# A change to a kernel

A Trainium2 kernel in raw Bass. Each change is traced through the code before it is run; then its result is given, and at the end why.

## The inputs

The reference program's inputs, by name, type and shape:

~~~text
x: float32 [4, 256, 256]
itok_BxS_13_99985: int32 [4, 256]
ctx_2048: float32 [4, 256, 256]
L0_attn_Wq: float32 [256, 256]
L0_attn_Wk: float32 [256, 256]
L0_attn_Wv: float32 [256, 256]
L0_attn_Wb: float32 [256, 16]
L0_attn_bb: float32 [16]
L0_attn_Wo: float32 [256, 256]
L0_ffn_router_weight: float32 [16, 256]
L0_ffn_router_bias: float32 [16]
L0_ffn_gate_up_proj: float32 [16, 256, 512]
L0_ffn_gate_up_proj_bias: float32 [16, 512]
L0_ffn_down_proj: float32 [16, 256, 256]
L0_ffn_down_proj_bias: float32 [16, 256]
L1_attn_wqkv: float32 [768, 256]
L1_attn_wg: float32 [256, 256]
L1_attn_wo: float32 [256, 256]
L1_attn_gn_weight: float32 [4]
L1_attn_gn_bias: float32 [4]
L1_xattn_w: float32 [256]
L1_xattn_u: float32 [256]
L1_ffn_sim_matrix: float32 [256, 32]
L1_ffn_gates: float32 [32]
L1_ffn_w_q: float32 [32, 64, 256]
L1_ffn_w_k: float32 [32, 64, 256]
L1_ffn_w_v: float32 [32, 64, 256]
L1_ffn_o_weights: float32 [32, 64, 256]
~~~

## The kernel

This version passes the check below. Parts that the changes do not touch are left out, as marked.

~~~python
from contextlib import ExitStack
import numpy as np
import concourse.bass as bass
from concourse import mybir
from concourse.alu_op_type import AluOpType as ALU
ACT = mybir.ActivationFunctionType
F32 = mybir.dt.float32
BF16 = mybir.dt.bfloat16
F32R = mybir.dt.float32r
I32 = mybir.dt.int32
AX = mybir.AxisListType.X
P = 128
NB, T, C = 4, 256, 256
TB = T // P
CC = C // P
H, D = 16, 16
NP = H // 2
Q = 32
# ... lines 19 to 24 left out
class Link:
    def __init__(self, eng, sem, per, it):
        self.eng, self.sem, self.per, self.it, self.n = eng, sem, per, it, 0
    def __call__(self, ins, behind=0):
        self.n += 1
        ins.then_inc(self.sem, 1)
        self.eng.wait_ge(self.sem, self.it * self.per + self.n - behind)
    def wait(self):
        self.eng.wait_ge(self.sem, self.it * self.per + self.n)
    def close(self):
        assert self.n == self.per, ("links", self.n, self.per)
def apart(eng, passed):
    eng.sem_inc(passed, 1)
def deferred(eng, stage, norm):
    stage(0, False)
    with eng.Fori(1, NB) as b:
        stage(b, True)
    norm(NB - 1)
def constants():
# ... lines 44 to 73 left out
    out["average"] = np.kron(np.eye(2, dtype=f32), np.full((64, 64), 1.0 / 64, f32))
# ... lines 75 to 80 left out
def build(nc, io, consts, out, debug=None):
    with ExitStack() as ctx:
        def sb(name, shape, dt=F32):
            return ctx.enter_context(nc.sbuf_tensor(name, shape, dt))
        ps = ctx.enter_context(nc.psum_tensor("ps", [P, 8 * 512], F32))
        def bank(n, k=1):
            return ps[:, 512 * n:512 * (n + k)]
        g = {
            "ident": sb("ident", [P, P]), "neg_half": sb("neg_half", [P, 8]),
            "xn": sb("xn", [P, NB, TB, C]), "xt": sb("xt", [P, CC, NB * T]),
            "ct": sb("ct", [P, NB, CC, T]),
        }
        g["passed"] = ctx.enter_context(nc.semaphore("passed"))
        g["ready"] = ctx.enter_context(nc.semaphore("ready"))
        g["norm_sems"] = [ctx.enter_context(nc.semaphore(f"norm_{n}")) for n in ("var_s", "rstd_s", "ys_s", "turn_s", "xt_s", "link_s")]
        def layer(run, stage):
            run(nc, io, consts, bank, g, out)
            if debug != stage or stage == "all":
                return True
            with nc.semaphore("finish") as finish, nc.Block() as block:
                @block.sync
                def _(sp):
                    sp.dma_start(out.rearrange("b (t p) c -> p b t c", p=P), g["xn"][:]).then_inc(finish, 16)
# ... lines 104 to 107 left out
        with ExitStack() as early:
# ... lines 109 to 111 left out
            with ExitStack() as later:
# ... lines 113 to 116 left out
                for run, stage in ((layer1_retention, "attn1"), (layer1_recurrence, "wkv"), (layer1_mixed_experts, "all")):
                    if not layer(run, stage):
# ... lines 119 to 122 left out
    def sem(name):
        return ctx.enter_context(nc.semaphore(f"{tag}_{name}"))
# ... lines 125 to 130 left out
def layer0_attention_in(nc, io, consts, bank, g, sb, sem, dram):
    ident, xn, xt, neg_half = (g[n] for n in ("ident", "xn", "xt", "neg_half"))
# ... lines 133 to 195 left out
    HG = H // NG
# ... lines 197 to 200 left out
    norm = Norm(nc, g, sb, bank(6), 0)
# ... lines 202 to 208 left out
    with nc.Block() as block:
        def run(**stages):
# ... lines 211 to 214 left out
            def beside_solve(i, stage, third):
                for name, *at in stage:
# ... lines 217 to 248 left out
            for stage in BESIDE_SOLVE[:SCORED]:
                beside_solve(0, stage, True)
# ... lines 251 to 366 left out
        def _(dve):
# ... lines 368 to 371 left out
            plink, flink, blink = (Link(dve, link, per, 0) for link, per in (
                (project_link, PROJECT_LINKS), (front_link, FRONT_LINKS), (back_link, BACK_LINKS)))
            def project(i, n):
                if n == 0:
                    if plink.n:
                        plink.close()
# ... lines 378 to 404 left out
            def turn(i, n):
                if n == 0:
                    if flink.n:
                        flink.close()
# ... lines 409 to 426 left out
            def residual(b, c):
                if c == 0:
                    if blink.n:
                        blink.close()
# ... lines 431 to 434 left out
                for gr in range(NG):
# ... lines 436 to 438 left out
                    gn = gain[rows, 1 - t, hs].rearrange("p (h a) -> p h a", a=1).broadcast_to([Q, HG, D])
                    blink(nc.vector.tensor_tensor(rhs[rows, hs, :], src, gn, ALU.mult))
                    nc.vector.tensor_tensor(rhs[rows, hs, :], rhs[rows, hs, :], v[rows, t, hs, :], ALU.add).then_inc(rhs_s, 1)
            def weigh(i):
# ... lines 443 to 445 left out
                flink(nc.vector.reciprocal(gtmp[:], gtmp[:]))
# ... lines 447 to 484 left out
            def outputs(b, n):
                if n == 1:
                    dve.wait_ge(ot_psum, b + 1)
                    ot = bank(6, 2).rearrange("p (t h d) -> p t h d", t=TB, h=H)
                    blink(nc.vector.reciprocal(rden[:], ot[:, :, :, D]))
# ... lines 490 to 498 left out
            plink.close()
            flink.close()
            blink.close()
# ... lines 502 to 694 left out
class Norm:
    def __init__(self, nc, g, sb, out_bank, before, links_before=None):
        self.nc, self.bank = nc, out_bank
        self.xn, self.xt, self.ident, self.neg_half, self.passed = (g[n] for n in ("xn", "xt", "ident", "neg_half", "passed"))
        self.y, self.ys = sb("y", [P, TB, C]), sb("ys", [P, TB, C])
        self.stats, self.mv, self.rstd = sb("stats", [P, TB, 6]), sb("mv", [P, TB, 2]), sb("rstd", [P, TB])
        self.var_s, self.rstd_s, self.ys_s, self.turn_s, self.xt_s, self.link_s = g["norm_sems"]
        self.before = NB * before
# ... lines 703 to 722 left out
def norm_measure(norm, dve, b):
    nc = norm.nc
    link = Link(dve, norm.link_s, 3, norm.links_before + b)
    for t in range(TB):
        st = nc.vector.bn_stats(norm.stats[:, t, :], norm.y[:, t, :])
    link(st)
# ... lines 729 to 731 left out
    link(ag)
# ... lines 733 to 740 left out
def norm_keep(norm, dve, b):
    dve.wait_ge(norm.ys_s, b + (norm.before + 1))
    apart(dve, norm.passed)
    norm.nc.vector.tensor_copy(norm.xn[:, b], norm.ys[:]).then_inc(norm.link_s, 1)
    dve.wait_ge(norm.link_s, (b + (norm.links_before + 1)) * 3)
# ... lines 746 to 748 left out
def layer0_experts_by_token_in(nc, io, bank, g, sb, sem, dram):
    E, VOCAB = NB, 12500
    SHARE = VOCAB // E
    ident, xn, xt, ct = (g[n] for n in ("ident", "xn", "xt", "ct"))
# ... lines 753 to 759 left out
    norm = Norm(nc, g, sb, bank(6), 1)
    ctx_in, ids_in, ct_psum, ct_s, mask_s = (sem(n) for n in ("ctx_in", "ids_in", "ct_psum", "ct_s", "mask_s"))
    z_psum, z_s, sz_s, hid_s, y_psum, y_s = (sem(n) for n in ("z_psum", "z_s", "sz_s", "hid_s", "y_psum", "y_s"))
    with nc.Block() as block:
# ... lines 764 to 769 left out
        def _(act):
# ... lines 771 to 773 left out
            def stage(b, before):
                for e in range(E):
                    act.wait_ge(z_s, b * E + e + 1 + E)
                    nc.scalar.activation(sz[:, e], z[:, e], ACT.Silu).then_inc(sz_s, 1)
                    if before and e == E - 1:
                        norm.scalar(act, b - 1)
            deferred(act, stage, lambda b: norm.scalar(act, b))
        @block.vector
        def _(dve):
# ... lines 783 to 794 left out
            dve.sem_inc(y_s, 1)
            def stage(b, before):
                def keep(e):
                    dve.wait_ge(z_psum, b * E + e + 1)
                    m = mask[:, e:e + 1, bass.ds(b * T, T)].broadcast_to([P, 2, T])
                    nc.vector.tensor_tensor(z[:, e].rearrange("p (f t) -> p f t", f=2), bank(e).rearrange("p (f t) -> p f t", f=2),
                                            m, ALU.mult).then_inc(z_s, 1)
                def gate(e):
                    dve.wait_ge(sz_s, b * E + e + 1)
                    dve.wait_ge(y_psum, b + 1)
                    nc.vector.tensor_tensor(hid[:, e].rearrange("p f t -> p (f t)"), sz[:, e], z[:, e], ALU.mult).then_inc(hid_s, 1)
                if before:
                    norm_measure(norm, dve, b - 1)
                keep(0)
                if before:
                    norm_scale(norm, dve, b - 1)
                for e in range(1, E):
                    keep(e)
                    gate(e - 1)
                    if before and e == 1:
                        norm_keep(norm, dve, b - 1)
                gate(E - 1)
                dve.wait_ge(y_psum, b + 2)
                y2 = bank(4, 2).rearrange("p (t c) -> p t c", t=TB)[:, :, 0:C]
                nc.vector.tensor_tensor(norm.y[:], y2, xn[:, b], ALU.add).then_inc(y_s, 1)
                dve.wait_ge(y_s, b + 2)
            deferred(dve, stage, lambda b: norm.vector(dve, b))
# ... lines 822 to 826 left out
        def _(pe):
# ... lines 828 to 835 left out
            def stage(b, before):
                for e in range(E):
                    pe.wait_ge(z_s, b * E + e + 1)
                    for f in range(2):
                        for k in range(CC):
                            mm = nc.tensor.matmul(bank(e)[:, f * T:f * T + T], ct[:, e, k, f * P:f * P + P], xt[:, k, bass.ds(b * T, T)],
                                                  start=(k == 0), stop=(k == CC - 1))
                    mm.then_inc(z_psum, 1)
                if before:
                    norm.tensor(pe, b - 1)
                pe.wait_ge(y_s, b + 1)
                for e in range(E):
                    pe.wait_ge(hid_s, b * E + e + 1)
                    for t in range(TB):
                        for f in range(2):
                            mm = nc.tensor.matmul(bank(4 + t)[:, 0:C], hid[:, e, f, t * P:t * P + P], ct[:, e, f, :],
                                                  start=(e == 0 and f == 0), stop=(e == E - 1 and f == 1))
                mm.then_inc(y_psum, 1)
            deferred(pe, stage, lambda b: norm.tensor(pe, b))
# ... lines 855 to 876 left out
def layer0_experts_by_router_in(nc, io, consts, bank, g, sb, sem, dram):
# ... lines 878 to 880 left out
    ident, xn, xt, neg_half, passed = (g[n] for n in ("ident", "xn", "xt", "neg_half", "passed"))
# ... lines 882 to 897 left out
    norm = Norm(nc, g, sb, bank(6), 2)
    stats, mv, rstd = sb("norm_stats", [P, NT, 6]), sb("norm_mv", [P, NT, 2]), sb("norm_rstd", [P, NT])
    rt_psum, rt_s, lg_psum, score_s, st_psum, st_s, bd_psum = (
        sem(n) for n in ("rt_psum", "rt_s", "lg_psum", "score_s", "st_psum", "st_s", "bd_psum"))
    gate_psum, up_psum, gate_s, sig_s, gs_s, up_s, hid_s, down_psum, acc_s = (
        sem(n) for n in ("gate_psum", "up_psum", "gate_s", "sig_s", "gs_s", "up_s", "hid_s", "down_psum", "acc_s"))
    route_s, stage_s, link_s = sem("route_s"), sem("stage_s"), sem("link_s")
    x_high_s, x_rest_s, w_high_s, w_rest_s, hid_high_s, hid_rest_s = (
        sem(n) for n in ("x_high_s", "x_rest_s", "w_high_s", "w_rest_s", "hid_high_s", "hid_rest_s"))
# ... lines 907 to 921 left out
    with nc.Block() as block:
# ... lines 923 to 971 left out
        def _(dve):
# ... lines 973 to 1001 left out
            route(nc.vector.reciprocal(count[:], count[:]))
# ... lines 1003 to 1006 left out
            def stage(x, e):
                if type(x) is not int or x:
                    dve.wait_ge(acc_s, x * 4)
                apart(dve, passed)
                nc.vector.tensor_copy(score2[:, e:e + 1], score[:, bass.ds(x, 1), :])
                nc.vector.tensor_copy(bias2[:, e:e + 1], gubt[:, bass.ds(x, 1), :]).then_inc(stage_s, 1)
                dve.wait_ge(stage_s, x * 2 + 1)
                nc.vector.tensor_scalar(bias2[:, e, 2:4], bias2[:, e, 2:4], 1.0, None, ALU.add).then_inc(stage_s, 1)
            stage(0, 0)
            def expert(x, e, first, last):
# ... lines 1017 to 1057 left out
                if first:
                    dve.wait_ge(bd_psum, 1)
                    nc.vector.tensor_tensor(acc[:].rearrange("p b t c -> p (b t c)"), bank(4, 4),
                                            xn[:].rearrange("p b t c -> p (b t c)"), ALU.add).then_inc(acc_s, 4)
# ... lines 1062 to 1064 left out
                if not last:
                    stage(x + 1, 1 - e)
# ... lines 1067 to 1075 left out
            link = Link(dve, link_s, 2, 0)
# ... lines 1077 to 1079 left out
            link(st)
            for n in range(NT):
                ag = nc.vector.bn_aggr(mv[:, n], stats[:, n])
            link(ag)
            nc.vector.tensor_scalar(rstd[:], mv[:, :, 1], LN_EPS, None, ALU.add).then_inc(norm.var_s, NB)
            dve.wait_ge(norm.rstd_s, norm.before + NB)
            for b in range(NB):
                for t in range(TB):
                    n = TB * b + t
                    sc = nc.vector.tensor_scalar(xn[:, b, t], acc[:, b, t], mv[:, n, 0:1], rstd[:, n:n + 1], ALU.subtract, ALU.mult)
# ... lines 1090 to 1108 left out
        def _(pe):
# ... lines 1110 to 1136 left out
                def project(n):
                    half, w = n // 2, n % 2
                    part = slice(half * HT, half * HT + HT)
                    pe.wait_ge(up_s, x * UNITS + n + 1)
                    for kind, done in ((0, gate_psum), (1, up_psum)):
                        col = slice(kind * F + w * P, kind * F + w * P + P)
                        for k in range(CC):
                            for a, b in ((w_high, x_high), (w_high, x_rest), (w_rest, x_high)):
                                mm = nc.tensor.matmul(bank(2 * (n % 2) + kind), a[:, e, k, col], b[:, k, part],
                                                      start=(k == 0 and b is x_high and a is w_high),
                                                      stop=(k == CC - 1 and a is w_rest))
                        mm.then_inc(done, 1)
                def down(x, e, k):
                    if k == 0:
                        pe.wait_ge(w_rest_s, x * 3 + 3)
                    pe.wait_ge(acc_s, x * 4 + k + 1)
                    pe.wait_ge(hid_rest_s, x * UNITS + (4 if k < 2 else 6))
                    for t in (2 * k, 2 * k + 1):
                        for w in range(2):
                            for a, b in ((hid_high, w_high), (hid_high, w_rest), (hid_rest, w_high)):
                                mm = nc.tensor.matmul(bank(4 + k)[:, t % 2 * C:t % 2 * C + C], a[:, w, t * P:t * P + P],
                                                      b[:, e, 2, w * C:w * C + C], start=(w == 0 and a is hid_high and b is w_high),
                                                      stop=(w == 1 and a is hid_rest))
                    mm.then_inc(down_psum, 1)
                pe.wait_ge(w_rest_s, x * 3 + 2)
                project(0)
                if not first:
                    for k in range(4):
                        down(x - 1, 1 - e, k)
                for n in range(1, UNITS):
                    project(n)
                    if first and n == 1:
                        biases()
                if last:
                    for k in range(4):
                        down(x, e, k)
            each_expert(pe, expert)
            for b in range(NB):
                pe.wait_ge(norm.ys_s, norm.before + b + 1)
                for c in range(CC):
                    for t in range(TB):
                        mm = nc.tensor.transpose(bank(4 + b)[:, c * T + t * P:c * T + t * P + P], xn[:, b, t, c * P:c * P + P], ident[:])
                mm.then_inc(norm.turn_s, 1)
def retention_inputs(io, consts, sb, sem, dram):
    RH, RD = 4, 64
    n = {
        "w_nat": sb("w_nat", [P, 10, C]),
        "xpos": sb("xpos", [P, TB, 2, 2, RD // 2]),
        "decay": sb("decay", [P, RH, 3 * P]),
        "average": sb("average", [P, P]),
        "gnw": sb("gnw", [P, 2]), "gnb": sb("gnb", [P, 2]), "c_in": sem("c_in"),
    }
    def load(sp):
        c_in = n["c_in"]
        for rows, name in ((slice(0, 6), "L1_attn_wqkv"), (slice(6, 8), "L1_attn_wg"), (slice(8, 10), "L1_attn_wo")):
            sp.dma_start(n["w_nat"][:, rows], io[name].rearrange("(n p) c -> p n c", p=P)).then_inc(c_in, 16)
        for name in ("xpos", "decay", "average"):
            sp.dma_start(n[name][:], consts[name]).then_inc(c_in, 16)
        for dst, name in (("gnw", "L1_attn_gn_weight"), ("gnb", "L1_attn_gn_bias")):
            for half in range(2):
                src = io[name].rearrange("(a k two) -> a two k", a=1, two=2)[:, half, :]
                sp.dma_start(n[dst][RD * half:RD * half + RD, :], src.broadcast_to([RD, 2]), allow_slow_non_contiguous=True).then_inc(c_in, 16)
    return n, load
def layer1_retention(nc, io, consts, bank, g, out):
    with ExitStack() as ctx:
        layer1_retention_in(nc, io, consts, bank, g, *tools(nc, ctx, "l1r"))
def layer1_retention_in(nc, io, consts, bank, g, sb, sem, dram):
    RH, RD = 4, 64
    ROT = RD // 2
    ident, xn, xt, neg_half, passed = (g[n] for n in ("ident", "xn", "xt", "neg_half", "passed"))
    w_nat, xpos, decay, average, gnw, gnb, c_in = (g["retention"][0][n] for n in ("w_nat", "xpos", "decay", "average", "gnw", "gnb", "c_in"))
    w_t = sb("w_t", [P, 10, CC, P])
    xs_t = sb("xs_t", [P, CC, T])
    qk = sb("qk", [P, TB, 2, RH, RD])
    rot = sb("rot", [P, TB, 2, RH, ROT])
    v = sb("v", [P, TB, RH, RD])
    qk_t = sb("qk_t", [P, 2, 2, T])
    s_t = sb("s_t", [P, RH, 3 * P])
    st6, mom, tot = sb("st6", [P, 2, 6]), sb("mom", [P, 2, 2]), sb("tot", [P, 2, 2])
    msq, vr, aw, ab = (sb(n, [P, 2]) for n in ("msq", "vr", "aw", "ab"))
# ... lines 1217 to 1229 stand in the diff
            stage(b, True, True)
        stage(NB - 1, True, False)
        norm(NB - 1)
    with nc.Block() as block:
        @block.sync
        def _(sp):
            g["mixed"][1](sp)
        @block.scalar
        def _(act):
            for n in range(5):
                act.wait_ge(wt_psum, n + 1)
                nc.scalar.copy(w_t[:, 2 * n:2 * n + 2].rearrange("p n k c -> p (n k c)"), bank(n)).then_inc(wt_s, 1)
            nc.scalar.copy(xs_t[:], xt[:, :, 0:T]).then_inc(xs_s, 1)
            def stage(b, before, after):
                for t in range(TB):
                    act.wait_ge(qkv_psum, b * TB + t + 1)
                    src = bank(2 * t, 2)[:, 0:3 * C].rearrange("p (h x d) -> p x h d", h=RH, x=3)
                    nc.scalar.copy(v[:, t], src[:, 2])
                    nc.scalar.copy(qk[:, t, :, :, ROT:RD], src[:, 0:2, :, ROT:RD]).then_inc(v_s, 1)
                act.wait_ge(gmin_s, b + 1)
                nc.scalar.activation(ge[:], gd[:], ACT.Exp).then_inc(gexp_s, 1)
                act.wait_ge(qkt_psum, b + 1)
                nc.scalar.copy(qk_t[:].rearrange("p x k t -> p (x k t)"), bank(5, 2)).then_inc(qkt_s, 1)
                if after:
                    act.wait_ge(g_psum, b + 1)
                    apart(act, passed)
                    nc.scalar.copy(xs_t[:], xt[:, :, bass.ds((b + 1) * T, T)]).then_inc(xs_s, 1)
                if before:
                    norm.scalar(act, b - 1)
            staged(act, stage, lambda b: norm.scalar(act, b))
# ... lines 1260 to 1267 stand in the diff
                    for x in range(2):
                        tab = xpos[:, t, x:x + 1]
                        nc.vector.tensor_tensor(qk[:, t, x, :, 0:ROT], src[:, x], tab[:, :, 0, :].broadcast_to([P, RH, ROT]), ALU.mult)
                        pair = src[:, x].rearrange("p h (n two) -> p h n two", two=2)
                        dst = rot[:, t, x].rearrange("p h (n two) -> p h n two", two=2)
                        sin = tab[:, :, 1, :].rearrange("p a (n two) -> p a n two", two=2)
                        for one in range(2):
                            mul = nc.vector.tensor_tensor(dst[:, :, :, one], pair[:, :, :, 1 - one],
                                                          sin[:, :, :, one].broadcast_to([P, RH, ROT // 2]), ALU.mult)
# ... lines 1277 to 1282 stand in the diff
                nc.vector.tensor_scalar(gd[:], bank(4), 20.0, None, ALU.min).then_inc(gmin_s, 1)
                if before:
                    norm_scale(norm, dve, b - 1)
                for h in range(RH):
                    dve.wait_ge(sc_psum, b * RH + h + 1)
                    nc.vector.tensor_tensor(s_t[:, h], bank(h)[:, 0:3 * P], decay[:, h], ALU.mult).then_inc(st_s, 1)
                if before:
                    norm_keep(norm, dve, b - 1)
# ... lines 1291 to 1299 stand in the diff
                link(bs)
                apart(dve, norm.passed)
                for k in range(2):
                    ag = nc.vector.bn_aggr(mom[:, k], st6[:, k])
# ... lines 1304 to 1314 stand in the diff
                link(nc.vector.tensor_tensor(ab[:], gnb[:], ab[:], ALU.subtract))
                for k in range(2):
                    ts = nc.vector.tensor_scalar(ret[:, k], bank(5)[:, k * T:k * T + T], aw[:, k:k + 1], ab[:, k:k + 1], ALU.mult, ALU.add)
# ... lines 1318 to 1323 stand in the diff
                link.close()
            staged(dve, stage, lambda b: norm.vector(dve, b))
        @block.gpsimd
        def _(pool):
            def stage(b, before, after):
                if before:
                    norm.gpsimd(pool, b - 1)
                pool.wait_ge(gvar_s, b + 1)
                nc.gpsimd.tensor_tensor(vr[:], vr[:], neg_half[:, 0:2], ALU.pow).then_inc(gstd_s, 1)
            staged(pool, stage, lambda b: norm.gpsimd(pool, b))
        @block.tensor
        def _(pe):
            pe.wait_ge(c_in, 16 * 10)
            for n in range(10):
                for k in range(CC):
                    mm = nc.tensor.transpose(bank(n // 2)[:, (n % 2) * C + k * P:(n % 2) * C + k * P + P], w_nat[:, n, k * P:k * P + P], ident[:])
                if n % 2:
                    mm.then_inc(wt_psum, 1)
            pe.wait_ge(wt_s, 5)
            def project(b):
                pe.wait_ge(xs_s, b + 1)
                for t in range(TB):
                    for n0, n1 in ((0, 4), (4, 6)):
                        for k in range(CC):
                            mm = nc.tensor.matmul(bank(2 * t, 2)[:, n0 * P:n1 * P], xs_t[:, k, t * P:t * P + P], w_t[:, n0:n1, k, :],
                                                  start=(k == 0), stop=(k == CC - 1))
                    mm.then_inc(qkv_psum, 1)
            project(0)
            def stage(b, before, after):
                for n in range(2):
                    for k in range(CC):
                        mm = nc.tensor.matmul(bank(4)[:, n * T:n * T + T], w_t[:, 6 + n, k, :], xs_t[:, k, :], start=(k == 0), stop=(k == CC - 1))
                mm.then_inc(g_psum, 1)
                pe.wait_ge(rot_s, b + 1)
                for x in range(2):
                    for k in range(2):
                        for t in range(TB):
                            mm = nc.tensor.transpose(bank(5 + x)[:, k * T + t * P:k * T + t * P + P],
                                                     qk[:, t, x, 2 * k:2 * k + 2, :].rearrange("p h d -> p (h d)"), ident[:])
                mm.then_inc(qkt_psum, 1)
                pe.wait_ge(qkt_s, b + 1)
                for h in range(RH):
                    rows, k = slice(RD * (h % 2), RD * (h % 2) + RD), h // 2
                    nc.tensor.matmul(bank(h)[:, 0:T], qk_t[rows, 1, k, 0:P], qk_t[rows, 0, k, :], start=True, stop=True)
                    mm = nc.tensor.matmul(bank(h)[:, T:T + P], qk_t[rows, 1, k, P:T], qk_t[rows, 0, k, P:T], start=True, stop=True)
                    mm.then_inc(sc_psum, 1)
                for h in range(RH):
                    pe.wait_ge(st_s, b * RH + h + 1)
                    rows, k = slice(RD * (h % 2), RD * (h % 2) + RD), h // 2
                    dst = bank(5)[rows, k * T:k * T + T]
                    nc.tensor.matmul(dst, v[:, 0, h, :], s_t[:, h, 0:T], start=True, stop=False, tile_position=(0, RD * (h % 2)))
# ... lines 1375 to 1386 stand in the diff
                        mm = nc.tensor.matmul(bank(5)[:, t * C:t * C + C], ret[:, k, t * P:t * P + P], w_t[:, 8:10, k, :], start=(k == 0), stop=(k == 1))
                mm.then_inc(y_psum, 1)
            staged(pe, stage, lambda b: norm.tensor(pe, b))
def layer1_recurrence(nc, io, consts, bank, g, out):
    with ExitStack() as ctx:
        layer1_recurrence_in(nc, io, bank, g, *tools(nc, ctx, "l1w"))
def layer1_recurrence_in(nc, io, bank, g, sb, sem, dram):
    START = -1.0e38
    ident, xn, xt, ct = (g[n] for n in ("ident", "xn", "xt", "ct"))
    w, u = sb("w", [P, CC]), sb("u", [P, CC])
    o1, p1, q1 = (sb(n, [P, CC, T + 1]) for n in ("o1", "p1", "q1"))
    uk, top = sb("uk", [P, CC, T]), sb("top", [P, CC, T])
    e4 = sb("e4", [P, 4, CC, T])
    pv, ev = sb("pv", [P, CC, T]), sb("ev", [P, CC, T])
    num, dnm = sb("num", [P, CC, T]), sb("dnm", [P, CC, T])
    y_t = sb("y_t", [P, CC, T])
    norm = Norm(nc, g, sb, bank(6), 4, 3)
    c_in, set_s, uk_s, o_s, exps_s, exp_s, ev_s, pv_s, yt_s, y_psum, link_s = (
        sem(n) for n in ("c_in", "set_s", "uk_s", "o_s", "exps_s", "exp_s", "ev_s", "pv_s", "yt_s", "y_psum", "link_s"))
    LINKS = 10
    with nc.Block() as block:
        @block.sync
        def _(sp):
            with nc.allow_non_contiguous_dma("two short vectors"):
                sp.dma_start(w[:], io["L1_xattn_w"].rearrange("(k p) -> p k", p=P)).then_inc(c_in, 16)
                sp.dma_start(u[:], io["L1_xattn_u"].rearrange("(k p) -> p k", p=P)).then_inc(c_in, 16)
        @block.scalar
        def _(act):
            def stage(b, before):
                act.wait_ge(exps_s, b + 1)
                nc.scalar.activation(e4[:].rearrange("p n k t -> p (n k t)"), e4[:].rearrange("p n k t -> p (n k t)"), ACT.Exp).then_inc(exp_s, 1)
                if before:
                    norm.scalar(act, b - 1)
            deferred(act, stage, lambda b: norm.scalar(act, b))
        @block.vector
        def _(dve):
            nc.vector.memset(o1[:, :, 0:1], START).then_inc(set_s, 1)
            nc.vector.memset(p1[:, :, 0:1], 0.0).then_inc(set_s, 1)
            nc.vector.memset(q1[:, :, 0:1], 0.0).then_inc(set_s, 1)
            dve.wait_ge(set_s, 3)
            dve.wait_ge(c_in, 32)
            dve.sem_inc(yt_s, 1)
            def stage(b, before):
                link = Link(dve, link_s, LINKS, b)
                if before:
                    norm_measure(norm, dve, b - 1)
                kt = xt[:, :, bass.ds(b * T, T)]
                vt = ct[:, b]
                prior = o1[:, :, 0:T]
                for k in range(CC):
                    sc = nc.vector.tensor_tensor_scan(o1[:, k, 1:T + 1], w[:, k:k + 1].broadcast_to([P, T]), kt[:, k, :], START, ALU.add, ALU.max)
                link(sc)
                dve.wait_ge(uk_s, b + 1)
                link(nc.vector.tensor_tensor(top[:], prior, uk[:], ALU.max))
                nc.vector.tensor_tensor(e4[:, 0], prior, top[:], ALU.subtract)
                nc.vector.tensor_tensor(e4[:, 1], uk[:], top[:], ALU.subtract)
                for k in range(CC):
                    nc.vector.scalar_tensor_tensor(out=e4[:, 2, k], in0=o1[:, k, 0:T], scalar=w[:, k:k + 1], in1=o1[:, k, 1:T + 1],
                                                   op0=ALU.add, op1=ALU.subtract)
                nc.vector.tensor_tensor(e4[:, 3], kt, o1[:, :, 1:T + 1], ALU.subtract).then_inc(exps_s, 1)
                if before:
                    norm_scale(norm, dve, b - 1)
                    norm_keep(norm, dve, b - 1)
                dve.wait_ge(exp_s, b + 1)
                for k in range(CC):
                    sc = nc.vector.tensor_tensor_scan(q1[:, k, 1:T + 1], e4[:, 2, k], e4[:, 3, k], 0.0, ALU.mult, ALU.add)
                link(sc)
                link(nc.vector.tensor_tensor(dnm[:], e4[:, 0], q1[:, :, 0:T], ALU.mult))
                link(nc.vector.tensor_tensor(dnm[:], dnm[:], e4[:, 1], ALU.add))
                link(nc.vector.reciprocal(dnm[:], dnm[:]))
                dve.wait_ge(pv_s, b + 1)
                for k in range(CC):
                    sc = nc.vector.tensor_tensor_scan(p1[:, k, 1:T + 1], e4[:, 2, k], pv[:, k], 0.0, ALU.mult, ALU.add)
                link(sc)
                link(nc.vector.tensor_tensor(num[:], e4[:, 0], p1[:, :, 0:T], ALU.mult))
                dve.wait_ge(ev_s, b + 1)
                link(nc.vector.tensor_tensor(num[:], num[:], ev[:], ALU.add))
                nc.vector.tensor_tensor(y_t[:], num[:], dnm[:], ALU.mult).then_inc(yt_s, 1)
                dve.wait_ge(y_psum, b + 1)
                dve.wait_ge(yt_s, b + 2)
                link(nc.vector.tensor_tensor(norm.y[:].rearrange("p t c -> p (t c)"), bank(0), xn[:, b].rearrange("p t c -> p (t c)"), ALU.add))
                link.close()
            deferred(dve, stage, lambda b: norm.vector(dve, b))
        @block.gpsimd
        def _(pool):
            pool.wait_ge(c_in, 32)
            def stage(b, before):
                pool.wait_ge(yt_s, b + 1)
                ub = u[:].rearrange("p (k a) -> p k a", a=1).broadcast_to([P, CC, T])
                nc.gpsimd.tensor_tensor(uk[:], xt[:, :, bass.ds(b * T, T)], ub, ALU.add).then_inc(uk_s, 1)
                if before:
                    norm.gpsimd(pool, b - 1)
                pool.wait_ge(exp_s, b + 1)
                nc.gpsimd.tensor_tensor(pv[:], e4[:, 3], ct[:, b], ALU.mult).then_inc(pv_s, 1)
                nc.gpsimd.tensor_tensor(ev[:], e4[:, 1], ct[:, b], ALU.mult).then_inc(ev_s, 1)
            deferred(pool, stage, lambda b: norm.gpsimd(pool, b))
        @block.tensor
        def _(pe):
            def stage(b, before):
                if before:
                    norm.tensor(pe, b - 1)
                pe.wait_ge(yt_s, b + 2)
                for t in range(TB):
                    for k in range(CC):
                        mm = nc.tensor.transpose(bank(0)[:, t * C + k * P:t * C + k * P + P], y_t[:, k, t * P:t * P + P], ident[:])
                mm.then_inc(y_psum, 1)
            deferred(pe, stage, lambda b: norm.tensor(pe, b))
# ... lines 1494 to 1512 left out
def layer1_mixed_experts_in(nc, io, consts, bank, g, out, sb, sem, dram):
# ... lines 1514 to 1517 left out
    ident, xn, xt, neg_half = (g[n] for n in ("ident", "xn", "xt", "neg_half"))
# ... lines 1519 to 1534 left out
        sem(n) for n in ("mean_s", "aff_psum", "sq_s", "rn_s", "ex_s", "exx_s", "r_s", "rt_psum", "rt_s",
                         "rp_psum", "mix_s"))
    sum_psum, sum_s, m_psum, m_s, y_psum, var_s, rstd_s, fin_s, out_s, chain = (
        sem(n) for n in ("sum_psum", "sum_s", "m_psum", "m_s", "y_psum", "var_s", "rstd_s", "fin_s", "out_s", "chain"))
    with nc.Block() as block:
# ... lines 1540 to 1558 left out
        def _(dve):
# ... lines 1560 to 1593 left out
            step(nc.vector.reciprocal(one[:, 3:4], one[:, 2:3]))
# ... lines 1595 to 1605 left out
            for b in range(NB):
                dve.wait_ge(y_psum, b + 1)
                step(nc.vector.tensor_tensor(y[:, b].rearrange("p t c -> p (t c)"), bank(b), xn[:, b].rearrange("p t c -> p (t c)"), ALU.add))
# ... lines 1609 to 1680 left out
~~~

## The check

Each version is built for the chip and then run in the instruction-level simulator with its race detector on. The run must end, and the outputs must be finite and agree with the reference within bounds. A version can fail by a data race, a semaphore race, a deadlock, NaN or inf, wrong values, a read of memory that it has not written, or a refusal by the build. The simulator fills memory that was never written with NaN and refuses most reads of bytes that still belong to an earlier tile.

## Change 1, to the kernel above

~~~diff
--- before.py
+++ after.py
@@ -1217,13 +1217,13 @@
     ge, gn, gd = (sb(n, [P, 2 * T]) for n in ("ge", "gn", "gd"))
     ret = sb("ret", [P, 2, T])
     norm = Norm(nc, g, sb, bank(7), 3, 2)
-    wt_psum, wt_s = sem("wt_psum"), sem("wt_s")
+    wt_psum, wt_s, rot_link = sem("wt_psum"), sem("wt_s"), sem("rot_link")
     xs_s, qkv_psum, g_psum, v_s, rot_s, qkt_psum, qkt_s = (
         sem(n) for n in ("xs_s", "qkv_psum", "g_psum", "v_s", "rot_s", "qkt_psum", "qkt_s"))
     sc_psum, st_s, ret_psum, mom_s, tot_psum, gvar_s, gstd_s, gmin_s, gexp_s, ym_s, y_psum, link_s = (
         sem(n) for n in ("sc_psum", "st_s", "ret_psum", "mom_s", "tot_psum", "gvar_s", "gstd_s", "gmin_s", "gexp_s", "ym_s",
                          "y_psum", "link_s"))
-    LINKS = 17
+    LINKS = 15
     def staged(eng, stage, norm):
         stage(0, False, True)
         with eng.Fori(1, NB - 1) as b:
@@ -1260,8 +1260,8 @@
         @block.vector
         def _(dve):
             dve.wait_ge(c_in, 16 * 10)
-            def stage(b, before, after):
-                link = Link(dve, link_s, LINKS, b)
+            def rotate(b):
+                link = Link(dve, rot_link, 2, b)
                 for t in range(TB):
                     dve.wait_ge(v_s, b * TB + t + 1)
                     src = bank(2 * t, 2)[:, 0:3 * C].rearrange("p (h x d) -> p x h d", h=RH, x=3)[:, 0:2, :, 0:ROT]
@@ -1277,6 +1277,10 @@
                     link(mul)
                     add = nc.vector.tensor_tensor(qk[:, t, :, :, 0:ROT], qk[:, t, :, :, 0:ROT], rot[:, t], ALU.add)
                 add.then_inc(rot_s, 1)
+                link.close()
+            rotate(0)
+            def stage(b, before, after):
+                link = Link(dve, link_s, LINKS, b)
                 if before:
                     norm_measure(norm, dve, b - 1)
                 dve.wait_ge(g_psum, b + 1)
@@ -1291,9 +1295,6 @@
                 dve.wait_ge(gexp_s, b + 1)
                 link(nc.vector.scalar_tensor_tensor(out=gn[:], in0=ge[:], scalar=2.0, in1=ge[:], op0=ALU.add, op1=ALU.mult))
                 link(nc.vector.tensor_scalar(gd[:], gn[:], 2.0, None, ALU.add))
-                link(nc.vector.reciprocal(ge[:], gd[:]))
-                link(nc.vector.tensor_tensor(gn[:], gn[:], ge[:], ALU.mult))
-                link(nc.vector.tensor_tensor(gn[:], gn[:], bank(4), ALU.mult))
                 dve.wait_ge(ret_psum, b + 1)
                 for k in range(2):
                     bs = nc.vector.bn_stats(st6[:, k], bank(5)[:, k * T:k * T + T])
@@ -1304,11 +1305,14 @@
                 link(ag)
                 link(nc.vector.tensor_tensor(msq[:], mom[:, :, 0], mom[:, :, 0], ALU.mult))
                 nc.vector.tensor_tensor(mom[:, :, 1], mom[:, :, 1], msq[:], ALU.add).then_inc(mom_s, 1)
+                link(nc.vector.reciprocal(ge[:], gd[:]))
                 dve.wait_ge(tot_psum, b + 1)
                 link(nc.vector.tensor_copy(tot[:].rearrange("p k m -> p (k m)"), bank(6)[:, 0:4]))
                 link(nc.vector.tensor_tensor(msq[:], tot[:, :, 0], tot[:, :, 0], ALU.mult))
                 nc.vector.scalar_tensor_tensor(out=vr[:], in0=tot[:, :, 1], scalar=LN_EPS, in1=msq[:], op0=ALU.add,
                                                op1=ALU.subtract).then_inc(gvar_s, 1)
+                link(nc.vector.tensor_tensor(gn[:], gn[:], ge[:], ALU.mult))
+                link(nc.vector.tensor_tensor(gn[:], gn[:], bank(4), ALU.mult))
                 dve.wait_ge(gstd_s, b + 1)
                 link(nc.vector.tensor_tensor(aw[:], vr[:], gnw[:], ALU.mult))
                 link(nc.vector.tensor_tensor(ab[:], tot[:, :, 0], aw[:], ALU.mult))
@@ -1318,6 +1322,8 @@
                 link(ts)
                 nc.vector.tensor_tensor(ret[:].rearrange("p k t -> p (k t)"), ret[:].rearrange("p k t -> p (k t)"), gn[:],
                                         ALU.mult).then_inc(ym_s, 1)
+                if after:
+                    rotate(b + 1)
                 dve.wait_ge(y_psum, b + 1)
                 y2 = bank(5).rearrange("p (t c) -> p t c", t=TB)
                 link(nc.vector.tensor_tensor(norm.y[:], y2, xn[:, b], ALU.add))
@@ -1375,12 +1381,12 @@
                     mm = nc.tensor.matmul(dst[:, P:T], v[:, 1, h, :], s_t[:, h, T:T + P], start=False, stop=True,
                                           tile_position=(0, RD * (h % 2)))
                 mm.then_inc(ret_psum, 1)
+                pe.wait_ge(mom_s, b + 1)
+                nc.tensor.matmul(bank(6)[:, 0:4], average[:], mom[:].rearrange("p k m -> p (k m)"), start=True, stop=True).then_inc(tot_psum, 1)
                 if after:
                     project(b + 1)
                 if before:
                     norm.tensor(pe, b - 1)
-                pe.wait_ge(mom_s, b + 1)
-                nc.tensor.matmul(bank(6)[:, 0:4], average[:], mom[:].rearrange("p k m -> p (k m)"), start=True, stop=True).then_inc(tot_psum, 1)
                 pe.wait_ge(ym_s, b + 1)
                 for t in range(TB):
                     for k in range(2):
~~~

### Trace

1. Hunks in order:
   - a new semaphore `rot_link`, and `LINKS` 17 to 15;
   - the rotary code moves into `rotate(b)` with its own `Link(dve, rot_link, 2, b)`, touching banks 0-3, `qk`, `rot`, `rot_s`;
   - `rotate(0)` runs before the first stage;
   - three links (`ge`, `gn`, `gn` with bank 4) leave the spot before `ret_psum`;
   - the reciprocal lands after `mom_s`, the two multiplies after `gvar_s`;
   - `rotate(b + 1)` goes between the `ym_s` increment and the `y_psum` wait;
   - on PE the `average` matmul (bank 6, `tot_psum`) moves ahead of `project(b + 1)` and `norm.tensor`.

2. Do the link counts close? Per stage: `gn`, `gd` make 2, `bs` 3, `ag` 4, `msq` 5, `ge` 6, `tot` 7, `msq` 8, two `gn` 10, `aw` 11, `ab` 12, `ab` 13, `ts` 14, `norm.y` 15. That equals `LINKS = 15`. `rotate` links `mul` once for each t, so 2. Both closes hold.

3. Do the rotate trips cover every b? `rotate(0)`, then stage 0 calls `rotate(1)`, loop trips b=1 and 2 call `rotate(2)` and `rotate(3)`, and stage 3 has `after` False. `rot_link` waits are 1,2; 3,4; 5,6; 7,8. `rot_s` reaches 4, and PE asks for b+1, at most 4.

4. Can `rotate(b + 1)` deadlock? For b=0 it waits for `v_s` 3 and 4. ACT needs `qkv_psum` 3 and 4, from `project(1)`. PE issues that after `mom_s` 1 and before `ym_s` 1, and it needs `xs_s` 2, which ACT posts after `g_psum` 1. DVE posts `mom_s` 1 after `ret_psum` 1, which PE posts earlier. For b=1, `norm.tensor(pe, 0)` also precedes the `ym_s` wait and needs scaled data whose `norm_scale` DVE issued earlier in the stage. The printed waits form no cycle.

5. Do the moved gate operations keep their data? `gd` is linked before `reciprocal(ge, gd)`. ACT rewrites `ge` only after `gmin_s` b+2. Bank 4 is read later now, but PE next writes it in stage b+1, after its `ym_s` b+1 wait, and DVE posts `ym_s` after the linked bank 4 read. Pool works on `vr` meanwhile, which the multiplies do not touch. These close.

6. Is the moved `average` matmul safe? Bank 6 held the transposes, which ACT copied before `qkt_s` b+1; PE waited for that. `mom` is complete at `mom_s`. `project(1)` then writes banks 0-3, whose scores DVE had read before `st_s` 4, which PE also waited for.

7. Are `qk` and `v` free when filled early? ACT overwrites them for b=1 after `qkv_psum` 3. PE matmuls complete in program order by the Trainium skill's TensorE page, so the stage 0 transposes and `v` matmuls are finished. DVE writes `qk[..., 0:ROT]` after `v_s`, hence later still.

8. What did the old place of `rot_s` order besides `qk`? Bank 5 carries `y` of stage b: PE writes it after `ym_s`, posts `y_psum` b+1, and DVE reads it in `link(nc.vector.tensor_tensor(norm.y[:], y2, xn[:, b], ALU.add))`. PE's next write to bank 5 is the transpose into `bank(5+x)` with x=0 in stage b+1, behind `pe.wait_ge(rot_s, b + 1)`.
   - Before: `rot_s` 2 came from DVE stage 1, after the linked `norm.y` read of stage 0. The wait covered bank 5.
   - After: `rotate(1)` posts `rot_s` 2 before DVE even waits for `y_psum` 1.

9. Does another wait cover it? PE from `y_psum` 1 onward: four g matmuls into bank 4, `g_psum` 2, the `rot_s` 2 wait, then the transposes into banks 5 and 6. No printed wait there depends on the `norm.y` read. DVE does `rotate(1)`, waits for `y_psum` 1, and reads all 512 columns of bank 5. With `rot_s` already 2, only the g matmuls separate PE from the overwrite. The middle trips b=1 and b=2 repeat this; stage 3 has no successor in this block.

10. This is a write after read across engines on the same bytes of bank 5, in all quadrants. The Trainium skill's PSUM page says TensorE writing and VectorE reading one bank and quadrant at once is a collision that hardware does not arbitrate. Depending on timing the read might see transposed `qk` data, but the missing order exists on every schedule.

11. Forecast: counts, deadlock and the moved gate code close. The first fault met should be the unordered access to bank 5 between the stage 0 `norm.y` read and the stage 1 transposes, reported as a data race before any value comparison.

Verdict before the run: it fails with a data race (chance of passing: 4 in 100).

### Result

The version failed with a data race.

~~~text
PsumBankConflict: PSUM bank conflict (core 0): PE WRITE(ps) and the earlier DVE READ(ps) both use PSUM bank 5, partitions 0-31, and nothing orders them: the earlier instruction is DVE instruction #1560 and engine PE is only synchronized with DVE instructions through #1559.
Prior Instruction I-7486 : DVE TensorTensor wait:S[l1r_y_psum]>=1 out=[dt.float32@l1r_y_set:[[512, 128], [1, 512]]] in=[dt.float32@ps_set+2560:[[4096, 128], [1, 512]], dt.float32@xn_set:[[2048, 128], [1, 512]]] op=AluOpType.add  update:S[l1r_link_s]++1
Current Instruction I-7863 :  PE Matmult wait:S[l1r_rot_s]>=R[PE_tmp_7860] out=[dt.float32@ps_set+2560:[[4096, 128], [1, 128]]] in=[dt.float32@ident_set:[[128, 128], [1, 128]], dt.float32@l1r_qk_set:[[1024, 128], [1, 128]]] start_tensor_calc=True stop_tensor_calc=True is_transpose=True tile_size=(128, 128) tile_position=(0, 0) 
~~~

## Trying a fix

Steps 8 to 10 found this fault: PE's `l1r_rot_s` wait no longer covers DVE #1560, the `norm.y` read of bank 5 (offset 2560). PE needs that read's completion; its link brings `link_s` to `(b + 1) * LINKS`, and waiting there keeps `rotate(b + 1)` early.

~~~diff
--- before.py
+++ after.py
@@ -1361,4 +1361,6 @@
                         mm = nc.tensor.matmul(bank(4)[:, n * T:n * T + T], w_t[:, 6 + n, k, :], xs_t[:, k, :], start=(k == 0), stop=(k == CC - 1))
                 mm.then_inc(g_psum, 1)
+                if before:
+                    pe.wait_ge(link_s, b * LINKS)
                 pe.wait_ge(rot_s, b + 1)
                 for x in range(2):
~~~

The `norm.y` link is the fifteenth of its stage, so PE in stage b waits for exactly the read of stage b - 1. That read needs only `y_psum` b, already posted by PE, so no cycle arises. Later `link_s` increments follow the counted ones, since DVE waits after each link. The remaining risk is a second fault in the moved code or in the left-out `Norm` methods; the printed order of banks 4 and 6 looks closed. Chance of passing: 90 in 100.

The patched version passed the check.

The patched version passed, so no second fault showed; it was not run on a chip. The patch cures the fault and keeps the early `rotate(b + 1)`. It gives up starting the stage b + 1 transposes before the `norm.y` read, those into bank 6 included. The forecast's "needs only `y_psum` b" is false: `rotate(b)` and its `v_s` waits also precede that read on DVE. PE issued `project(b)` earlier, so no cycle follows.

## Why change 1 failed

Before the change, `rot_s` b+2 came from DVE's next stage, after the linked `norm.y` add of stage b, so PE's `pe.wait_ge(rot_s, b + 1)` also protected bank 5.

The deciding rule is in the message and on the Trainium skill's PSUM page: two engines on one bank and quadrant must be ordered, since hardware does not arbitrate. A chip would be exposed to a collision or overwritten `y` whenever the two overlap or PE comes first; how often that happens was not measured.

The trace in hindsight. The forecast was right. Steps 8 and 9 decided it and hold: they saw that the old position of `rot_s` also covered bank 5, and found no other wait between `y_psum` 1 and the transposes.

Step 4 rested partly on left-out lines, the body of `norm.tensor` and its waits. The failing run stops at the conflict and does not settle that doubt, but the patched version keeps the same order and ends. Its pass also leaves no checker complaint on the moved gate operations, the moved `average` matmul or the early filling of `qk` and `v`.

To carry over. When a block that posts a semaphore is moved ahead of other work on its engine, list every access between its old and new place, and check whether the waiter on another engine relied on that semaphore for those accesses too, such as a PSUM bank it is about to overwrite.
